# A change to a kernel

A Trainium2 kernel in raw Bass. Each change is traced through the code before it is run; then its result is given, and at the end why.

## The inputs

From the reference program:

~~~python
kernel_name = 'mk_decoder_preln_d1_seqx_r8_0eb1ec'
~~~

The reference program's inputs, by name, type and shape:

~~~text
x: float32 [32, 56, 128]
ctx_1024: float32 [32, 1500, 128]
L0_attn_W_ih: float32 [80, 128]
L0_attn_W_hh: float32 [80, 20]
L0_attn_b_ih: float32 [80]
L0_attn_b_hh: float32 [80]
L0_attn_W_mu: float32 [3, 20]
L0_attn_b_mu: float32 [3]
L0_attn_W_sig: float32 [1, 20]
L0_attn_b_sig: float32 [1]
L0_xattn_WQ: float32 [128, 1024]
L0_xattn_WK: float32 [128, 1024]
L0_xattn_WV: float32 [128, 1024]
L0_xattn_WO: float32 [1024, 128]
L0_xattn_bO: float32 [128]
L0_ffn_W_router: float32 [128, 4]
L0_ffn_W1: float32 [4, 128, 512]
L0_ffn_b1: float32 [4, 512]
L0_ffn_Wo: float32 [512, 128]
L0_ffn_bo: float32 [128]
L0_ffn_ln_gamma: float32 [128]
L0_ffn_ln_beta: float32 [128]
~~~

## The kernel

This version passes the check below. Parts that the changes do not touch are left out, as marked.

~~~python
from contextlib import ExitStack
import concourse.bass as bass
from concourse import mybir
F32 = mybir.dt.float32
F32R = mybir.dt.float32r
I32 = mybir.dt.int32
ALU = mybir.AluOpType
ACT = mybir.ActivationFunctionType
AX = mybir.AxisListType
def decoder_layer(nc, x, ctx_1024, W_ih, W_hh, b_ih, b_hh, W_mu, b_mu, W_sig, b_sig,
                  WQ, WK, WV, WO, bO, W_router, W1, b1, Wo, bo, ln_gamma, ln_beta, out):
    B, S, D = x.shape
    L = ctx_1024.shape[1]
    PE = W_hh.shape[1]
    NB = W_mu.shape[0]
    E, _, FF = W1.shape
    DK = 64
    H = WQ.shape[1] // DK
    TOK = 2 * S
    PAIRS = B // 2
    CH = 12
    CR = L // CH
    HQ = H * S
    HALF = HQ // 2
# ... lines 25 to 30 left out
    G4 = 4
    MB = FF // 128
    GROUPS = PAIRS // G4
# ... lines 34 to 40 stand in the diff
            return stack.enter_context(nc.sbuf_tensor(name, shape, dt))
        ps = stack.enter_context(nc.psum_tensor("ps", [128, 8, 512], F32))
        score_ps = [ps[0:CR, 2 * n:2 * n + 2, 0:HALF] for n in range(2)]
        usum_ps = ps[:, 4:6, 0:HALF]
        SIDE = 6
        resid = sb("resid", [TOK, PAIRS * D])
        resid_k = resid[:].rearrange("p (k d) -> p k d", k=PAIRS)
        xnorm = sb("xnorm", [TOK, PAIRS, D])
        xT = sb("xT", [D, PAIRS, TOK])
        ident = sb("ident", [128, 128])
        ones = sb("ones", [128, 128])
        ones_r = sb("ones_r", [128, 128], F32R)
        qk_w = sb("qk_w", [D, H, D])
        vo_w = sb("vo_w", [D, H, D])
        bO_row = sb("bO_row", [1, D])
# ... lines 56 to 62 stand in the diff
        veps = sb("veps", [TOK, PAIRS])
        rstd = sb("rstd", [TOK, PAIRS])
        minus_half = sb("minus_half", [TOK, PAIRS])
        ctx_raw = [sb(f"ctx_raw{n}", [128, CH * D]) for n in range(2)]
        ctx_in = [r[0:CR, :].rearrange("p (c d) -> p c d", c=CH) for r in ctx_raw]
        ctx_hi = [sb(f"ctx_hi{n}", [CR, CH, D], F32R) for n in range(2)]
        ctx_lo = [sb(f"ctx_lo{n}", [CR, CH, D], F32R) for n in range(2)]
        ctxT_hi = [sb(f"ctxT_hi{n}", [D, L], F32R) for n in range(2)]
        ctxT_lo = [sb(f"ctxT_lo{n}", [D, L], F32R) for n in range(2)]
        q_hi = [sb(f"q_hi{n}", [D, HQ], F32R) for n in range(2)]
        q_lo = [sb(f"q_lo{n}", [D, HQ], F32R) for n in range(2)]
        p_hi = [sb(f"p_hi{n}", [CR, 2, HALF], F32R) for n in range(3)]
        p_lo = [sb(f"p_lo{n}", [CR, 2, HALF], F32R) for n in range(3)]
        max_diag = sb("max_diag", [128, HQ], F32R)
# ... lines 77 to 84 left out
        at = [0]
        def cut(size, parts=128):
            at[0] += size
            assert at[0] <= ARENA
            return arena[0:parts, at[0] - size:at[0]]
# ... lines 90 to 94 left out
        at[0] = 0
# ... lines 96 to 124 left out
        rel = cut(TOK, TOK)
        causal = cut(TOK, TOK)
# ... lines 127 to 132 stand in the diff
        wq_raw = ctx_raw[1][:, 0:H * DK]
        wk_raw = w1_sb[:].rearrange("p e f -> p (e f)")[:, 0:H * DK]
# ... lines 135 to 153 stand in the diff
            "biased_cleared lstm_w_ps lstm_w_sb "
            "ln_step ln_var rstd_done ln_done xT_ps xT_sb ones_r_made "
# ... lines 156 to 158 left out
            "turned_w turned_w_sb folded folded_sb bits_set "
# ... lines 160 to 174 stand in the diff
        CP = 4
        PC = CH // CP
        def side_work(i, k):
# ... lines 178 to 191 stand in the diff
                        count[letter] += 1
            return rows
        def bank_read(what, which, i, k):
# ... lines 195 to 201 stand in the diff
            else:
# ... lines 203 to 211 left out
        def sequence(eng, period):
            for k in range(2):
                period(0, k)
            with eng.Fori(1, PAIRS - 1) as i:
                for k in range(2):
# ... lines 217 to 222 stand in the diff
        block = stack.enter_context(nc.Block())
        @block.sync
        def _(sp):
            sp.dma_start(resid_k, x.rearrange("b s d -> (b s) d").rearrange("(k p) d -> p k d", p=TOK)).then_inc(s["x_in"], 16)
            sp.dma_start(w_in[0:4 * PE, :], W_ih).then_inc(s["lstm_w_in"], 16)
            sp.dma_start(w_hh_in[0:4 * PE, :], W_hh).then_inc(s["lstm_w_in"], 16)
            sp.dma_start(w_head_in[0:NB, :], W_mu).then_inc(s["lstm_w_in"], 16)
            sp.dma_start(w_head_in[NB:NB + 1, :], W_sig).then_inc(s["lstm_w_in"], 16)
            need(sp, "biased_cleared", 2)
            sp.dma_start(headT[PE:PE + 1, 0:NB], b_mu.rearrange("(a n) -> a n", a=1)).then_inc(s["bias_in"], 16)
            sp.dma_start(headT[PE:PE + 1, NB:NB + 1], b_sig.rearrange("(a n) -> a n", a=1)).then_inc(s["bias_in"], 16)
            sp.dma_start(whhT[PE:PE + 1, :], b_ih.rearrange("(a n) -> a n", a=1)).then_inc(s["bias_in"], 16)
            sp.dma_start(whhT[PE + 1:PE + 2, :], b_hh.rearrange("(a n) -> a n", a=1)).then_inc(s["bias_in"], 16)
            sp.dma_start(wq_raw, WQ).then_inc(s["attn_w_in"], 16)
            sp.dma_start(wk_raw, WK).then_inc(s["attn_w_in"], 16)
            sp.dma_start(wv_raw, WV).then_inc(s["attn_w_in"], 16)
            sp.dma_start(wo_raw[:], WO.rearrange("(c p) n -> p c n", p=128)).then_inc(s["attn_w_in"], 16)
            sp.dma_start(bO_row[:], bO.rearrange("(a n) -> a n", a=1)).then_inc(s["attn_w_in"], 16)
            sp.dma_start(ctx_in[0], ctx_1024[0].rearrange("(p c) d -> p c d", p=CR)).then_inc(s["ctx_in0"], 16)
# ... lines 242 to 249 stand in the diff
            out_k = out.rearrange("b s d -> (b s) d").rearrange("(k p) d -> p k d", p=TOK)
            for g in range(GROUPS):
                need(sp, "out_made", g + 1)
                sp.dma_start(out_k[:, G4 * g:G4 * g + G4, :], o_sb[:, g % 2]).then_inc(s[f"out_stored{g % 2}"], 16)
            for n in range(2):
                sp.wait_ge(s[f"out_stored{n}"], 16 * (GROUPS // 2))
        @block.gpsimd
        def _(pool):
# ... lines 258 to 264 left out
            g.memset(ident[:], 0.0).then_inc(s["identity_made"], 1)
            pool.wait_ge(s["identity_made"], 1)
            g.affine_select(out=ident[:], in_=ident[:], compare_op=ALU.not_equal, fill=1.0, base=0,
# ... lines 268 to 280 stand in the diff
            g.memset(pos[:, 1:2], -float(S)).then_inc(s["rel_made"], 1)
            pool.wait_ge(s["rel_made"], 1)
            g.affine_select(out=pos[:, 1:2], in_=pos[:, 1:2], compare_op=ALU.is_ge, fill=0.0, base=-S,
                            pattern=[[0, 1]], channel_multiplier=1).then_inc(s["rel_made"], 1)
# ... lines 285 to 287 left out
            g.affine_select(out=causal_v, in_=causal_v, compare_op=ALU.is_ge, fill=0.0, base=0,
                            pattern=[[-S, 2], [-1, S]], channel_multiplier=1).then_inc(s["causal_made"], 1)
# ... lines 290 to 295 left out
            g.affine_select(out=pick_b, in_=pick_b, compare_op=ALU.is_ge, fill=0.0, base=0,
                            pattern=[[-PAIRS, 2], [0, S]], channel_multiplier=1).then_inc(s["picks_made"], 1)
            g.affine_select(out=pick_k, in_=pick_k, compare_op=ALU.not_equal, fill=1.0, base=0,
                            pattern=[[-1, PAIRS]], channel_multiplier=1).then_inc(s["picks_made"], 1)
            pool.wait_ge(s["picks_made"], 4)
            g.affine_select(out=pick_b, in_=pick_b, compare_op=ALU.is_ge, fill=0.0, base=PAIRS - 1,
# ... lines 302 to 307 stand in the diff
                need(pool, "weighted", CH * (nb - 1))
                g.tensor_tensor(ctx_hi[k][:, chunks, :], ctx_in[k][:, chunks, :], ones[0:CR, None, :].to_broadcast((CR, PC, D)), ALU.mult).then_inc(s["ctx_hi_done"], 1)
                need(pool, "ctx_hi_done", CP * nb + part + 1)
                g.tensor_tensor(ctx_lo[k][:, chunks, :], ctx_in[k][:, chunks, :], ctx_hi[k][:, chunks, :].bitcast(F32),
                                ALU.subtract).then_inc(s["ctx_lo_done"], 1)
            for part in range(CP):
                context_halves(0, 0, part)
            for q in range(GROUPS):
# ... lines 316 to 324 stand in the diff
                    need(pool, "prob_done", CH * b + j + 1)
                    summed = prob_sum[:, :, k, :]
                    chunk = [probs[n].rearrange("p a (h q) -> p (a h) q", h=HB) for n in range(3)]
                    if j == 1:
                        if k == 0:
                            need(pool, "sums_ps", 4 * i)
                        g.tensor_tensor(summed, chunk[0], chunk[1], ALU.add).then_inc(s["prob_added"], 1)
                    else:
                        need(pool, "prob_added", (CH - 1) * b + j - 1)
# ... lines 334 to 345 stand in the diff
            pe.wait_ge(s["identity_made"], 2)
# ... lines 347 to 349 left out
            tr(ps[0:PE, 3, 256:256 + NB + 1], w_head_in[0:NB + 1, :], ident[0:NB + 1, 0:NB + 1]).then_inc(s["lstm_w_ps"], 1)
            def turn_tokens(banks, count, q):
                pe.wait_ge(s["ln_done"], GROUPS * (count - 1) + q + 1)
                for t in range(G4):
                    m = tr(ps[:, banks[q], t * TOK:(t + 1) * TOK], xnorm[:, G4 * q + t, :], ident[0:TOK, 0:TOK])
                m.then_inc(s["xT_ps"], 1)
# ... lines 356 to 395 left out
            def fold(f):
                need(pe, "turned_w_sb", f + 1)
                need(pe, "folded_sb", 2 * f)
                for n in range(2):
                    part = slice(DK * n, DK * n + DK)
# ... lines 401 to 406 stand in the diff
                    if which == 0:
# ... lines 408 to 430 left out
                elif what == "project":
# ... lines 432 to 434 left out
                    for n in range(4):
# ... lines 436 to 441 stand in the diff
                               xT[:, bass.ds(i + 1, 1), :].rearrange("p k t -> p (k t)"), start=True, stop=True)
# ... lines 443 to 527 left out
            def period(i, k):
# ... lines 529 to 537 left out
                for j in range(CH):
# ... lines 539 to 544 left out
                    for half in range(2):
                        if j or not first:
                            weigh(*behind, half)
                        beside(j, 2 + half)
            sequence(pe, period)
            for half in range(2):
                weigh(B - 1, 1, CH - 1, half)
            for n in range(4):
                if n >= 2:
                    need(pe, "recip_done", 4 * (PAIRS - 1) + n - 1)
                side("sums", n, SIDE + n % 2, PAIRS, 0)
            for n in range(4):
                if n < 2:
                    need(pe, "recip_done", 4 * (PAIRS - 1) + n + 3)
# ... lines 559 to 607 stand in the diff
            ctx_pairs = ctx_1024.rearrange("(i n) (p c) d -> n p i (c d)", n=2, p=CR)
# ... lines 609 to 613 left out
            def copy_tokens(banks, count, q):
                need(act, "xT_ps", GROUPS * (count - 1) + q + 1)
                a(xT[:, G4 * q:G4 * q + G4, :].rearrange("d k t -> d (k t)"), ps[:, banks[q], 0:GT], ACT.Copy).then_inc(s["xT_sb"], 1)
            act.wait_ge(s["lstm_w_ps"], 1)
            need(act, "biased_cleared", 2)
# ... lines 619 to 624 stand in the diff
                copy_tokens(TOKEN_BANKS[0], 1, q)
# ... lines 626 to 720 left out
            def take_u(i, k):
                need(act, "weighted", CH * (2 * i + k))
# ... lines 723 to 728 stand in the diff
                last = isinstance(i, int) and i == PAIRS - 1 and k == 1
                for j in range(CH):
# ... lines 731 to 734 left out
                    a(probs[j % 3], score_ps[j % 2], ACT.Exp, scale=SCALE).then_inc(s["prob_done"], 1)
# ... lines 736 to 746 left out
                    for what, which, bank in slot_work(i, k, j):
                        if what == "turn":
                            turned_hi(i, k, which, bank)
                        elif what == "spread":
# ... lines 751 to 776 stand in the diff
        @block.vector
        def _(dve):
            v = nc.vector
            ln_steps = [0]
            def norm_step(m):
# ... lines 782 to 809 stand in the diff
            def then(m):
# ... lines 811 to 931 left out
            def add_heads(pair, which, bank):
# ... lines 933 to 936 left out
                for n in range(4):
# ... lines 938 to 945 left out
                    else:
                        m = v.scalar_tensor_tensor(tile, product, scale, tile, ALU.mult, ALU.add)
                    m.then_inc(s["head_added"], 1)
# ... lines 949 to 954 stand in the diff
                        turned_lo(i, k, which, bank)
                    elif what == "max":
                        read_max(i, k, which, bank)
                    elif what == "sums":
# ... lines 959 to 964 stand in the diff
            query_lo(-1, 1)
            need(dve, "bO_added", 1)
            def period(i, k):
                b = 2 * i + k
                first = isinstance(i, int) and i == 0 and k == 0
                last = isinstance(i, int) and i == PAIRS - 1 and k == 1
                for j in range(CH):
# ... lines 972 to 976 left out
                    if j in DVE_HI:
                        need(dve, "prob_done", c + 1)
                        v.tensor_copy(p_hi[j % 3][:], probs[j % 3]).then_inc(s["prob_hi_dve"], 1)
                        need(dve, "prob_hi_dve", len(DVE_HI) * b + DVE_HI.index(j) + 1)
                    else:
# ... lines 982 to 987 stand in the diff
            take_u(PAIRS, 0)
            for n in range(4):
# ... lines 990 to 1021 stand in the diff
                m.then_inc(s["y_step"], 1)
# ... lines 1023 to 1041 stand in the diff
                step(m)
# ... lines 1043 to 1054 stand in the diff
def kernel(**inputs):
    import numpy as _np
# ... lines 1057 to 1069 left out
~~~

## The check

Each version is built for the chip and then run in the instruction-level simulator with its race detector on. The run must end, and the outputs must be finite and agree with the reference within bounds. A version can fail by a data race, a semaphore race, a deadlock, NaN or inf, wrong values, a read of memory that it has not written, or a refusal by the build. The simulator fills memory that was never written with NaN and refuses most reads of bytes that still belong to an earlier tile.

## Change 1, to the kernel above

~~~diff
--- before.py
+++ after.py
@@ -34,7 +34,6 @@
     GT = G4 * TOK
     U8 = 2 * G4
     ITERS = S // U8
-    ONEHOT_STEPS = 5 + 2 * (E - 1) - 1
     assert CR * CH == L and RB * 128 == HQ and PAIRS % G4 == 0 and S % U8 == 0
     with ExitStack() as stack:
         def sb(name, shape, dt=F32):
@@ -56,7 +55,9 @@
         w1_sb = sb("w1_sb", [D, E, FF])
         b1_sb = sb("b1_sb", [E, FF])
         wo_sb = sb("wo_sb", [128, MB, D])
-        rows_sb = sb("rows_sb", [1, 3, D])
+        rows_sb = sb("rows_sb", [1, 2, D])
+        bo_sb = sb("bo_sb", [D, 1])
+        pick_e = sb("pick_e", [E, E, 128], F32R)
         wr_sb = sb("wr_sb", [D, E])
         stats = sb("stats", [TOK, PAIRS, 6])
         meanvar = sb("meanvar", [TOK, PAIRS, 2])
@@ -127,6 +128,7 @@
         i_idx = cut(TOK, TOK)
         pos = cut(4, TOK)
         wsum = cut(PAIRS, TOK)
+        pick_e_in = cut(E * 128, E).rearrange("p (e c) -> p e c", e=E)
         jp1_int = cut(S, B).bitcast(I32)
         idx_int = cut(TOK, TOK).bitcast(I32)
         p_int = cut(1, TOK).bitcast(I32)
@@ -135,19 +137,26 @@
         wv_raw = w1_sb[:].rearrange("p e f -> p (e f)")[:, H * DK:2 * H * DK]
         wT_sb = sb("wT_sb", [128, 2, 3, D])
         at[0] = 0
-        experts_in = cut(2 * E * D, TOK).rearrange("p (n e d) -> p n e d", n=2, e=E)
-        expertsT = [cut(E * GT).rearrange("p (e k t) -> p e k t", e=E, k=G4) for n in range(2)]
         inter = [cut(MB * GT).rearrange("p (m t) -> p m t", m=MB) for n in range(2)]
-        onehotT = cut(PAIRS * TOK, E)
+        at[0] = 9 * HQ
+        yT_sb = [cut(GT) for n in range(2)]
+        at[0] = 11 * HQ
         seen = cut(PAIRS, TOK)
         best = cut(PAIRS, TOK)
         logits = cut(PAIRS * E, TOK).rearrange("p (k e) -> p k e", e=E)
         is_best = cut(PAIRS * E, TOK).rearrange("p (k e) -> p k e", e=E)
         onehot = cut(PAIRS * E, TOK)
         onehot_k = onehot.rearrange("p (k e) -> p k e", e=E)
-        rows_b = cut(3 * D, TOK).rearrange("p (n d) -> p n d", n=3)
+        rows_b = cut(2 * D, TOK).rearrange("p (n d) -> p n d", n=2)
         y_sb = ctx_raw[0][0:TOK, 0:2 * G4 * D].rearrange("p (n k d) -> p n k d", n=2, k=G4)
         o_sb = ctx_raw[1][0:TOK, 0:2 * G4 * D].rearrange("p (n k d) -> p n k d", n=2, k=G4)
+        w1_hi = [ctxT_hi[e // 2][:, e % 2 * FF:(e % 2 + 1) * FF] for e in range(E)]
+        w1_lo = [ctxT_lo[e // 2][:, e % 2 * FF:(e % 2 + 1) * FF] for e in range(E)]
+        b1_r = ctx_hi[0][0:E, 0:8, :].rearrange("p c d -> p (c d)").rearrange("p (n f) -> p n f", n=2)
+        onehotT = [ctx_lo[0][0:E, :, :].rearrange("p c d -> p (c d)")[:, q * GT:(q + 1) * GT] for q in range(GROUPS - 1)] + [
+            ctx_hi[0][0:E, 8:CH, :].rearrange("p c d -> p (c d)")[:, 0:GT]]
+        xT_halves = max_diag[:].rearrange("p (n t) -> p n t", n=2)
+        expert_x = [t[:].rearrange("p (n t) -> p n t", n=2) for t in (*q_hi, *q_lo)]
         s = {name: stack.enter_context(nc.semaphore("s_" + name)) for name in (
             "x_in lstm_w_in bias_in attn_w_in ffn_w_in ctx_in0 ctx_in1 out_stored0 out_stored1 "
             "identity_made ones_made minus_made indices_made rel_made causal_made picks_made zeros_made "
@@ -160,15 +169,18 @@
             "ctx_hi_done ctx_lo_done ctxT_ps ctxT_hi_done ctxT_lo_done q_ps q_staged q_hi_done q_lo_done "
             "max_ps max_read max_found diag_done spread_ps neg_done seeded scored prob_done prob_hi_done prob_hi_dve "
             "prob_lo_done prob_added weighted u_act u_dve sums_ps recip_done projected head_added x2_done "
-            "rows_ps rows_copied logit_ps onehot_step onehotT_ps onehotT_sb masked expT_ps expT_sb hid_ps hid_act "
-            "y_ps y_added y_step y_var y_pow out_made"
+            "pick_e_made pick_e_sb rows_ps rows_copied logit_ps logits_read onehot_step onehot_made onehotT_ps onehotT_sb "
+            "w1_hi_done w1_lo_done b1_hi_done b1_lo_done xT_hi_done xT_lo_done mask_ps masked expert_used hid_ps hid_act "
+            "yT_ps yT_sb y_ps y_step y_var y_pow out_made"
         ).split()}
         def need(eng, name, value):
             if not isinstance(value, int) or value > 0:
                 eng.wait_ge(s[name], value)
         PLACES = ("mmmm ssms smpm m.pm m.pm m.pm mqmm mqmm mtmq t.dd q... t...",
                   "mmm. mm.m mm.m mm.. m.m. m.m. m.tm mm.. mmt. ..dd .... t...")
-        PIECES = {"m": "max", "d": "spread", "t": "turn", "s": "sums", "p": "project", "q": "query"}
+        LAST_POWERS = (1, 2, 4)
+        LAST_PLACES = ".... .... .... .x.. .... .x.l .x.. ...l ...l .... o.o. o..."
+        PIECES = {"x": "tokens", "l": "logits", "o": "onehot", "m": "max", "d": "spread", "t": "turn", "s": "sums", "p": "project", "q": "query"}
         DVE_HI = (9, 10, 11)
         def hi_count(b, j):
             return (CH - len(DVE_HI)) * b + sum(n not in DVE_HI for n in range(j + 1))
@@ -178,14 +190,13 @@
             first = isinstance(i, int) and i == 0
             last = isinstance(i, int) and i == PAIRS - 1
             skipped = ""
-            if last and k == 1:
-                skipped += "md"
+            words = LAST_PLACES if last and k == 1 else PLACES[k]
             if last:
                 skipped += "tq"
             if first:
                 skipped += "sp"
             rows, count = [], dict.fromkeys(PIECES, 0)
-            for slot, word in enumerate(PLACES[k].split()):
+            for slot, word in enumerate(words.split()):
                 for place, letter in enumerate(word):
                     if letter != "." and letter not in skipped:
                         rows.append(((slot, place), PIECES[letter], count[letter], SIDE + len(rows) % 2))
@@ -195,7 +206,9 @@
             nb = 2 * i + k + 1
             return {"turn": ("ctxT_lo_done", MP * (nb + 1) + which + 1), "max": ("max_read", RB * MP * nb + which + 1),
                     "spread": ("neg_done", 2 * nb + which + 1), "sums": ("recip_done", 4 * (i - 1) + which + 1),
-                    "project": ("head_added", H * (i - 1) + 4 * (which + 1)), "query": ("q_staged", 4 * (i + 1) + which + 1)}[what]
+                    "project": ("head_added", H * (i - 1) + 4 * (which + 1)), "query": ("q_staged", 4 * (i + 1) + which + 1),
+                    "tokens": ("xT_sb", 2 * GROUPS + which + 1), "logits": ("logits_read", which + 1),
+                    "onehot": ("onehotT_sb", which + 1)}[what]
         def side_banks(i, k):
             if isinstance(i, int) and i == 0 and k == 0:
                 before = {SIDE + 1: ("neg_done", 1), SIDE: ("neg_done", 2)}
@@ -217,6 +230,8 @@
                     period(i, k)
             for k in range(2):
                 period(PAIRS - 1, k)
+        Y_STEPS, Y_READ = 5, 3
+        YT_BANK, Y_BANK, ROWS_BANK = 4, 5, 5
         FOLD_BANK = 4
         SELF_BANK = (4, 5, 0, 1)
         TOKEN_BANKS = ((4, 5, 6, 7), (2, 3, 4, 5), (0, 1, 2, 3))
@@ -242,8 +257,9 @@
             sp.dma_start(b1_sb[:], b1).then_inc(s["ffn_w_in"], 16)
             sp.dma_start(wo_sb[:], Wo.rearrange("(m p) n -> p m n", p=128)).then_inc(s["ffn_w_in"], 16)
             sp.dma_start(wr_sb[:], W_router).then_inc(s["ffn_w_in"], 16)
-            for n, row in enumerate((bo, ln_gamma, ln_beta)):
+            for n, row in enumerate((ln_gamma, ln_beta)):
                 sp.dma_start(rows_sb[:, n, :], row.rearrange("(a n) -> a n", a=1)).then_inc(s["ffn_w_in"], 16)
+            sp.dma_start(bo_sb[:], bo.rearrange("(d a) -> d a", a=1)).then_inc(s["ffn_w_in"], 16)
             need(sp, "turned_w", H // 2)
             sp.dma_start(ctx_in[1], ctx_1024[1].rearrange("(p c) d -> p c d", p=CR)).then_inc(s["ctx_in1"], 16)
             sp.dma_start(w1_sb[:], W1.rearrange("e h i -> h e i")).then_inc(s["ffn_w_in"], 16)
@@ -268,13 +284,13 @@
                             pattern=[[-1, 128]], channel_multiplier=1).then_inc(s["identity_made"], 1)
             g.memset(ones[:], 1.0).then_inc(s["ones_made"], 1)
             g.memset(minus_half[:], -0.5).then_inc(s["minus_made"], 1)
-            def powers(count):
-                for q in range(GROUPS):
-                    tiles = slice(G4 * q, G4 * q + G4)
-                    pool.wait_ge(s["ln_var"], GROUPS * (count - 1) + q + 1)
-                    g.tensor_tensor(rstd[:, tiles], veps[:, tiles], minus_half[:, tiles], ALU.pow).then_inc(s["rstd_done"], 1)
+            def power(count, q):
+                tiles = slice(G4 * q, G4 * q + G4)
+                pool.wait_ge(s["ln_var"], GROUPS * (count - 1) + q + 1)
+                g.tensor_tensor(rstd[:, tiles], veps[:, tiles], minus_half[:, tiles], ALU.pow).then_inc(s["rstd_done"], 1)
             pool.wait_ge(s["minus_made"], 1)
-            powers(1)
+            for q in range(GROUPS):
+                power(1, q)
             g.iota(jp1_int, [[1, S]], base=1, channel_multiplier=0).then_inc(s["indices_made"], 1)
             g.iota(idx_int.rearrange("p (b i) -> p b i", b=2), [[0, 2], [1, S]], base=0, channel_multiplier=0).then_inc(s["indices_made"], 1)
             g.iota(p_int, [[0, 1]], base=1, channel_multiplier=1).then_inc(s["indices_made"], 1)
@@ -302,6 +318,10 @@
                             pattern=[[PAIRS, 2], [0, S]], channel_multiplier=-1).then_inc(s["picks_made"], 1)
             g.affine_select(out=pick_k, in_=pick_k, compare_op=ALU.not_equal, fill=1.0, base=-PAIRS,
                             pattern=[[-1, PAIRS]], channel_multiplier=1).then_inc(s["picks_made"], 1)
+            g.memset(pick_e_in, 0.0).then_inc(s["pick_e_made"], 1)
+            pool.wait_ge(s["pick_e_made"], 1)
+            g.affine_select(out=pick_e_in, in_=pick_e_in, compare_op=ALU.not_equal, fill=1.0, base=0,
+                            pattern=[[-1, E], [0, 128]], channel_multiplier=1).then_inc(s["pick_e_made"], 1)
             def context_halves(i, k, part):
                 nb, chunks = 2 * i + k, slice(PC * part, PC * part + PC)
                 need(pool, f"ctx_in{k}", 16 * (i + 1))
@@ -316,9 +336,15 @@
                 tiles = slice(G4 * q, G4 * q + G4)
                 pool.wait_ge(s["norm_in"], q + 1)
                 g.tensor_tensor(wsum[:, tiles], wsum[:, tiles], minus_half[:, tiles], ALU.pow).then_inc(s["norm_done"], 1)
-            powers(2)
+            for q in range(GROUPS):
+                power(2, q)
             need(pool, "ln_done", 2 * GROUPS)
             g.tensor_tensor(resid_k, resid_k, bO_b[:, None, :].to_broadcast((TOK, PAIRS, D)), ALU.add).then_inc(s["bO_added"], 1)
+            def expert_halves(e):
+                need(pool, "scored", CH * (B - 1 + e // 2))
+                g.tensor_tensor(w1_hi[e], w1_sb[:, e, :], ones[:, None, :].to_broadcast((128, MB, 128)), ALU.mult).then_inc(s["w1_hi_done"], 1)
+                need(pool, "w1_hi_done", e + 1)
+                g.tensor_tensor(w1_lo[e], w1_sb[:, e, :], w1_hi[e].bitcast(F32), ALU.subtract).then_inc(s["w1_lo_done"], 1)
             def period(i, k):
                 b = 2 * i + k
                 for j in range(1, CH):
@@ -334,12 +360,22 @@
                         g.tensor_tensor(summed, summed, chunk[j % 3], ALU.add).then_inc(s["prob_added"], 1)
                     if j % 2 == 0 and j // 2 <= CP and not (isinstance(i, int) and i == PAIRS - 1 and k == 1):
                         context_halves(i + k, 1 - k, j // 2 - 1)
+                    if isinstance(i, int) and i == PAIRS - 1 and k == 1:
+                        if j in LAST_POWERS:
+                            power(3, LAST_POWERS.index(j))
+                        elif j == 7:
+                            pool.wait_ge(s["ffn_w_in"], 16 * 7)
+                            expert_halves(0)
+                        elif j == 9:
+                            expert_halves(1)
             sequence(pool, period)
-            powers(3)
+            expert_halves(2)
+            expert_halves(3)
+            power(3, GROUPS - 1)
             for n in range(GROUPS):
+                tiles = slice(G4 * n, G4 * n + G4)
                 pool.wait_ge(s["y_var"], n + 1)
-                g.tensor_tensor(rstd[:, G4 * n:G4 * n + G4], veps[:, G4 * n:G4 * n + G4], minus_half[:, 0:G4],
-                                ALU.pow).then_inc(s["y_pow"], 1)
+                g.tensor_tensor(rstd[:, tiles], veps[:, tiles], minus_half[:, 0:G4], ALU.pow).then_inc(s["y_pow"], 1)
         @block.tensor
         def _(pe):
             mm, tr = nc.tensor.matmul, nc.tensor.transpose
@@ -401,6 +437,18 @@
                     mm(ps[:, FOLD_BANK + n, 0:D], wT_sb[part, f % 2, 0, :], wT_sb[part, f % 2, 1, :], start=True, stop=True)
                     m = mm(ps[:, FOLD_BANK + n, D:2 * D], wT_sb[part, f % 2, 2, :], wo_raw[part, f, :], start=True, stop=True)
                 m.then_inc(s["folded"], 1)
+            def router_logits(q, bank):
+                if q == 0:
+                    pe.wait_ge(s["ffn_w_in"], 16 * 7)
+                pe.wait_ge(s["xT_sb"], 2 * GROUPS + q + 1)
+                for t in range(G4):
+                    m = mm(ps[0:TOK, bank, t * E:(t + 1) * E], xT[:, G4 * q + t, :], wr_sb[:], start=True, stop=True)
+                m.then_inc(s["logit_ps"], 1)
+            def turn_onehot(q, bank):
+                pe.wait_ge(s["onehot_made"], GROUPS - 1 if q < GROUPS - 1 else GROUPS)
+                for t in range(G4):
+                    m = tr(ps[0:E, bank, t * TOK:(t + 1) * TOK], onehot[:, (G4 * q + t) * E:(G4 * q + t + 1) * E], ident[0:TOK, 0:TOK])
+                m.then_inc(s["onehotT_ps"], 1)
             def side(what, which, bank, i, k):
                 nk, nb = 1 - k, 2 * i + k + 1
                 if what == "turn":
@@ -436,6 +484,12 @@
                         h = 4 * which + n
                         m = mm(ps[0:TOK, bank, n * D:(n + 1) * D], u_sum[:, h].rearrange("p b q -> p (b q)"), vo_w[:, h, :], start=True, stop=True)
                     m.then_inc(s["projected"], 1)
+                elif what == "tokens":
+                    turn_tokens((bank,) * GROUPS, 3, which)
+                elif what == "logits":
+                    router_logits(which, bank)
+                elif what == "onehot":
+                    turn_onehot(which, bank)
                 elif what == "query":
                     for n in range(4):
                         m = mm(ps[:, bank, n * TOK:(n + 1) * TOK], qk_w[:, 4 * which + n, :],
@@ -559,49 +613,71 @@
                 else:
                     need(pe, "head_added", H * (PAIRS - 1) + 4 * (n - 1))
                 side("project", n, SIDE + n % 2, PAIRS, 0)
-            pe.wait_ge(s["ffn_w_in"], 16 * 7)
-            mm(ps[0:TOK, 5, 0:3 * D], ones[0:1, 0:TOK], rows_sb[:].rearrange("p n d -> p (n d)"), start=True, stop=True).then_inc(s["rows_ps"], 1)
-            for q in range(GROUPS):
-                turn_tokens(TOKEN_BANKS[2], 3, q)
-            for t in range(PAIRS):
-                if t % G4 == 0:
-                    pe.wait_ge(s["xT_sb"], 8 + t // G4 + 1)
-                m = mm(ps[0:TOK, 4, t * E:(t + 1) * E], xT[:, t, :], wr_sb[:], start=True, stop=True)
-            m.then_inc(s["logit_ps"], 1)
-            pe.wait_ge(s["onehot_step"], ONEHOT_STEPS)
-            for q in range(GROUPS):
+            mm(ps[0:TOK, ROWS_BANK, 0:2 * D], ones[0:1, 0:TOK], rows_sb[:].rearrange("p n d -> p (n d)"), start=True, stop=True).then_inc(s["rows_ps"], 1)
+            def spread_mask(n, e):
+                u = E * n + e
+                if u < 2:
+                    need(pe, "head_added", H * (PAIRS - 1) + 4 * (3 + u))
+                need(pe, "masked", u - 1)
+                if e == 0:
+                    pe.wait_ge(s["onehotT_sb"], max(n + 1, GROUPS - 1))
+                mm(ps[:, SIDE + e % 2, 0:GT], pick_e[:, e, :], onehotT[n], start=True, stop=True).then_inc(s["mask_ps"], 1)
+            def hidden(n, e):
+                need(pe, "masked", E * n + e + 1)
+                if n == 0:
+                    need(pe, "w1_lo_done", e + 1)
+                for m_ in range(MB):
+                    cols, o_ps = slice(m_ * 128, (m_ + 1) * 128), ps[:, m_, 0:GT]
+                    if e == 0:
+                        need(pe, "hid_act", MB * (n - 1) + m_ + 1)
+                        for half in range(2):
+                            mm(o_ps, b1_r[:, half, cols], onehotT[n], start=(half == 0), stop=False)
+                    for w, x_half in ((w1_hi[e], 0), (w1_lo[e], 0), (w1_hi[e], 1)):
+                        last = e == E - 1 and x_half == 1
+                        m = mm(o_ps, w[:, cols], expert_x[e][:, x_half, :], start=False, stop=last)
+                    if e == E - 1:
+                        m.then_inc(s["hid_ps"], 1)
+                    elif m_ == MB - 1:
+                        m.then_inc(s["expert_used"], 1)
+            def output(n):
+                need(pe, "yT_sb", n)
+                for m_ in range(MB):
+                    need(pe, "hid_act", MB * n + m_ + 1)
+                    m = mm(ps[:, YT_BANK, 0:GT], wo_sb[:, m_, :], inter[n % 2][:, m_, :], start=(m_ == 0), stop=(m_ == MB - 1))
+                m.then_inc(s["yT_ps"], 1)
+            def turn_output(n):
+                need(pe, "yT_sb", n + 1)
+                if n:
+                    need(pe, "y_step", Y_STEPS * (n - 1) + Y_READ)
                 for t in range(G4):
-                    m = tr(ps[0:E, q, t * TOK:(t + 1) * TOK], onehot[:, (G4 * q + t) * E:(G4 * q + t + 1) * E], ident[0:TOK, 0:TOK])
-                m.then_inc(s["onehotT_ps"], 1)
-            def turn_experts(n):
-                for t in range(G4):
-                    tile = G4 * n + t
-                    need(pe, "masked", tile + 1)
-                    need(pe, "expT_sb", tile - 1)
-                    for e in range(E):
-                        m = tr(ps[:, SIDE + t % 2, e * TOK:(e + 1) * TOK], experts_in[:, t % 2, e, :], ident[0:TOK, 0:TOK])
-                    m.then_inc(s["expT_ps"], 1)
-            turn_experts(0)
-            pe.wait_ge(s["onehotT_sb"], GROUPS)
+                    m = tr(ps[0:TOK, Y_BANK, t * D:(t + 1) * D], yT_sb[n % 2][:, t * TOK:(t + 1) * TOK], ident[:])
+                m.then_inc(s["y_ps"], 1)
+            pe.wait_ge(s["b1_lo_done"], 1)
+            spread_mask(0, 0)
+            spread_mask(0, 1)
             for n in range(GROUPS):
-                if n + 1 < GROUPS:
-                    turn_experts(n + 1)
-                need(pe, "expT_sb", G4 * (n + 1))
-                for m_ in range(MB):
-                    need(pe, "hid_act", MB * (n - 1) + m_ + 1)
-                    o_ps, cols = ps[:, m_, 0:GT], slice(m_ * 128, (m_ + 1) * 128)
-                    mm(o_ps, b1_sb[:, cols], onehotT[:, n * GT:(n + 1) * GT], start=True, stop=False)
-                    for e in range(E):
-                        m = mm(o_ps, w1_sb[:, e, cols], expertsT[n % 2][:, e].rearrange("p k t -> p (k t)"), start=False, stop=(e == E - 1))
-                    m.then_inc(s["hid_ps"], 1)
-                need(pe, "y_added", n - 1)
-                for t in range(G4):
-                    for m_ in range(MB):
-                        if t == 0:
-                            need(pe, "hid_act", MB * n + m_ + 1)
-                        m = mm(ps[0:TOK, 4 + n % 2, t * D:(t + 1) * D], inter[n % 2][:, m_, t * TOK:(t + 1) * TOK], wo_sb[:, m_, :],
-                               start=(m_ == 0), stop=(m_ == MB - 1))
-                m.then_inc(s["y_ps"], 1)
+                for e in range(E):
+                    hidden(n, e)
+                    u = E * n + e + 2
+                    if u < E * GROUPS:
+                        spread_mask(u // E, u % E)
+                    if n == 0 and e == 2:
+                        turn_tokens((YT_BANK,) * GROUPS, 3, GROUPS - 1)
+                    if n == 1 and e == 0:
+                        pe.wait_ge(s["rows_copied"], 1)
+                        router_logits(GROUPS - 1, ROWS_BANK)
+                    if n == 1 and e == 2:
+                        turn_onehot(GROUPS - 1, YT_BANK)
+                if n == 1:
+                    pe.wait_ge(s["onehotT_sb"], GROUPS)
+                    pe.wait_ge(s["logits_read"], GROUPS)
+                    output(0)
+                elif n > 1:
+                    turn_output(n - 2)
+                    output(n - 1)
+            turn_output(GROUPS - 2)
+            output(GROUPS - 1)
+            turn_output(GROUPS - 1)
         @block.scalar
         def _(act):
             a = nc.scalar.activation
@@ -619,6 +695,8 @@
             a(wihT, ps[:, 3, 0:4 * PE], ACT.Copy).then_inc(s["lstm_w_sb"], 1)
             a(whhT[0:PE, :], ps[0:PE, 3, 128:128 + 4 * PE], ACT.Copy).then_inc(s["lstm_w_sb"], 1)
             a(headT[0:PE, :], ps[0:PE, 3, 256:256 + NB + 1], ACT.Copy).then_inc(s["lstm_w_sb"], 1)
+            act.wait_ge(s["pick_e_made"], 2)
+            a(pick_e[:], pick_e_in, ACT.Copy).then_inc(s["pick_e_sb"], 1)
             act.wait_ge(s["ones_made"], 1)
             a(ones_r[:], ones[:], ACT.Copy).then_inc(s["ones_r_made"], 1)
             for q in range(GROUPS):
@@ -723,6 +801,9 @@
                 if k == 1:
                     need(act, "projected", 4 * i)
                 a(u_sum[:, 0:HB, 1 - k, :], usum_ps[:, 0, :].rearrange("p (h q) -> p h q", h=HB), ACT.Copy).then_inc(s["u_act"], 1)
+            def copy_onehot(q, bank):
+                need(act, "onehotT_ps", q + 1)
+                a(onehotT[q], ps[0:E, bank, 0:GT], ACT.Copy).then_inc(s["onehotT_sb"], 1)
             def period(i, k):
                 b = 2 * i + k
                 first = isinstance(i, int) and i == 0 and k == 0
@@ -751,26 +832,31 @@
                             negate_max(i, k, which, bank)
                         elif what == "query":
                             stage_query(i, which, bank)
+                        elif what == "tokens":
+                            copy_tokens((bank,) * GROUPS, 3, which)
+                        elif what == "onehot":
+                            copy_onehot(which, bank)
+                    if last and j == 6:
+                        act.wait_ge(s["ffn_w_in"], 16 * 7)
+                        need(act, "weighted", CH * (B - 1))
+                        a(b1_r[:, 0, :], b1_sb[:], ACT.Copy).then_inc(s["b1_hi_done"], 1)
                     if j == CH - 1 and not (isinstance(i, int) and i == PAIRS - 1):
                         query_hi(i, k)
             sequence(act, period)
             take_u(PAIRS, 0)
-            for q in range(GROUPS):
-                copy_tokens(TOKEN_BANKS[2], 3, q)
-            for q in range(GROUPS):
-                need(act, "onehotT_ps", q + 1)
-                a(onehotT[:, q * GT:(q + 1) * GT], ps[0:E, q, 0:GT], ACT.Copy).then_inc(s["onehotT_sb"], 1)
-            def copy_experts(n):
-                need(act, "hid_ps", MB * (n - 1))
-                for t in range(G4):
-                    need(act, "expT_ps", G4 * n + t + 1)
-                    a(expertsT[n % 2][:, :, t, :], ps[:, SIDE + t % 2, 0:E * TOK].rearrange("p (e t) -> p e t", e=E),
-                      ACT.Copy).then_inc(s["expT_sb"], 1)
-            copy_experts(0)
+            def group_halves(n):
+                need(act, "masked", E * n)
+                a(xT_halves[:, 0, :], xT[:, G4 * n:G4 * n + G4, :].rearrange("d k t -> d (k t)"), ACT.Copy).then_inc(s["xT_hi_done"], 1)
+            act.wait_ge(s["spread_ps"], 2 * B)
+            group_halves(0)
             for n in range(GROUPS):
+                if n == 0:
+                    copy_tokens((YT_BANK,) * GROUPS, 3, GROUPS - 1)
                 if n + 1 < GROUPS:
-                    copy_experts(n + 1)
-                need(act, "y_ps", n - 1)
+                    group_halves(n + 1)
+                if n == 1:
+                    copy_onehot(GROUPS - 1, YT_BANK)
+                need(act, "yT_ps", n - 1)
                 for m_ in range(MB):
                     need(act, "hid_ps", MB * n + m_ + 1)
                     a(inter[n % 2][:, m_, :], ps[:, m_, 0:GT], ACT.Gelu).then_inc(s["hid_act"], 1)
@@ -782,28 +868,28 @@
                 ln_steps[0] += 1
                 m.then_inc(s["ln_step"], 1)
                 dve.wait_ge(s["ln_step"], ln_steps[0])
+            def moments(count, q):
+                group = range(G4 * q, G4 * q + G4)
+                for t in group:
+                    m = v.bn_stats(stats[:, t, :], resid_k[:, t, :])
+                norm_step(m)
+                for t in group:
+                    m = v.bn_aggr(meanvar[:, t, :], stats[:, t, :])
+                norm_step(m)
+                v.tensor_scalar(veps[:, G4 * q:G4 * q + G4], meanvar[:, G4 * q:G4 * q + G4, 1], 1e-5, None, ALU.add).then_inc(s["ln_var"], 1)
+            def scale(count, q):
+                dve.wait_ge(s["rstd_done"], GROUPS * (count - 1) + q + 1)
+                for t in range(G4 * q, G4 * q + G4):
+                    m = v.tensor_scalar(xnorm[:, t, :], resid_k[:, t, :], meanvar[:, t, 0:1], rstd[:, t:t + 1], ALU.subtract, ALU.mult)
+                m.then_inc(s["ln_done"], 1)
             def layer_norm(count, before=None):
-                def moments(q):
+                for q in range(GROUPS):
                     if before:
                         before(q)
-                    group = range(G4 * q, G4 * q + G4)
-                    for t in group:
-                        m = v.bn_stats(stats[:, t, :], resid_k[:, t, :])
-                    norm_step(m)
-                    for t in group:
-                        m = v.bn_aggr(meanvar[:, t, :], stats[:, t, :])
-                    norm_step(m)
-                    v.tensor_scalar(veps[:, G4 * q:G4 * q + G4], meanvar[:, G4 * q:G4 * q + G4, 1], 1e-5, None, ALU.add).then_inc(s["ln_var"], 1)
-                def scale(q):
-                    dve.wait_ge(s["rstd_done"], GROUPS * (count - 1) + q + 1)
-                    for t in range(G4 * q, G4 * q + G4):
-                        m = v.tensor_scalar(xnorm[:, t, :], resid_k[:, t, :], meanvar[:, t, 0:1], rstd[:, t:t + 1], ALU.subtract, ALU.mult)
-                    m.then_inc(s["ln_done"], 1)
-                moments(0)
-                for q in range(1, GROUPS):
-                    moments(q)
-                    scale(q - 1)
-                scale(GROUPS - 1)
+                    moments(count, q)
+                    if q:
+                        scale(count, q - 1)
+                scale(count, GROUPS - 1)
             dve.wait_ge(s["x_in"], 16)
             layer_norm(1)
             gauss_count = [0]
@@ -949,6 +1035,39 @@
                 if which == 3:
                     need(dve, "head_added", H * (pair + 1))
                     v.tensor_tensor(tile, tile, odd_heads[:], ALU.add).then_inc(s["x2_done"], 1)
+            route_count = [0]
+            def route(m):
+                route_count[0] += 1
+                m.then_inc(s["onehot_step"], 1)
+                dve.wait_ge(s["onehot_step"], route_count[0])
+            def choose_experts(lo, hi):
+                x, k = slice(lo, hi), hi - lo
+                dve.wait_ge(s["logits_read"], hi // G4)
+                route(v.tensor_reduce(best[:, x], logits[:, x, :], AX.X, ALU.max))
+                route(v.tensor_tensor(is_best[:, x, :], logits[:, x, :], best[:, x, None].to_broadcast((TOK, k, E)), ALU.is_equal))
+                v.tensor_copy(seen[:, x], is_best[:, x, 0])
+                route(v.tensor_copy(onehot_k[:, x, 0], is_best[:, x, 0]))
+                for e in range(1, E):
+                    m = v.scalar_tensor_tensor(onehot_k[:, x, e], seen[:, x], 0.5, is_best[:, x, e], ALU.is_lt, ALU.mult)
+                    if e + 1 < E:
+                        route(m)
+                        route(v.tensor_tensor(seen[:, x], seen[:, x], is_best[:, x, e], ALU.max))
+                m.then_inc(s["onehot_made"], hi // G4 - lo // G4)
+            def read_logits(q, bank):
+                dve.wait_ge(s["logit_ps"], q + 1)
+                v.tensor_copy(logits[:, G4 * q:G4 * q + G4, :].rearrange("p k e -> p (k e)"), ps[0:TOK, bank, 0:G4 * E]).then_inc(s["logits_read"], 1)
+            def beside_last_batch(j):
+                if j in (0, 1, 3):
+                    if j == 0:
+                        need(dve, "x2_done", PAIRS - 1)
+                    moments(3, (0, 1, 3).index(j))
+                elif j in (2, 4, 5):
+                    scale(3, (2, 4, 5).index(j))
+                elif j == 7:
+                    dve.wait_ge(s["b1_hi_done"], 1)
+                    v.tensor_tensor(b1_r[:, 1, :], b1_sb[:], b1_r[:, 0, :].bitcast(F32), ALU.subtract).then_inc(s["b1_lo_done"], 1)
+                elif j == 9:
+                    choose_experts(0, G4 * (GROUPS - 1))
             def side_reads(i, k, j, places):
                 for what, which, bank in slot_work(i, k, j, places):
                     if what == "turn":
@@ -959,6 +1078,8 @@
                         invert_sums(i - 1, which, bank)
                     elif what == "project":
                         add_heads(i - 1, which, bank)
+                    elif what == "logits":
+                        read_logits(which, bank)
             query_lo(-1, 0)
             for n in range(RB * MP):
                 read_max(-1, 1, n, SIDE + n % 2)
@@ -982,6 +1103,8 @@
                         need(dve, "prob_hi_done", hi_count(b, j))
                     v.tensor_tensor(p_lo[j % 3][:], probs[j % 3], p_hi[j % 3][:].bitcast(F32), ALU.subtract).then_inc(s["prob_lo_done"], 1)
                     side_reads(i, k, j, (2, 3))
+                    if last:
+                        beside_last_batch(j)
                     if j == CH - 1 and not (isinstance(i, int) and i == PAIRS - 1):
                         query_lo(i, k)
             sequence(dve, period)
@@ -990,32 +1113,20 @@
                 invert_sums(PAIRS - 1, n, SIDE + n % 2)
             for n in range(4):
                 add_heads(PAIRS - 1, n, SIDE + n % 2)
-            need(dve, "x2_done", PAIRS)
-            dve.wait_ge(s["rows_ps"], 1)
-            v.tensor_copy(rows_b.rearrange("p n d -> p (n d)"), ps[0:TOK, 5, 0:3 * D]).then_inc(s["rows_copied"], 1)
-            layer_norm(3)
-            route_count = [0]
-            def route(m):
-                route_count[0] += 1
-                m.then_inc(s["onehot_step"], 1)
-                dve.wait_ge(s["onehot_step"], route_count[0])
-            dve.wait_ge(s["logit_ps"], 1)
-            route(v.tensor_copy(logits.rearrange("p k e -> p (k e)"), ps[0:TOK, 4, 0:PAIRS * E]))
-            route(v.tensor_reduce(best, logits, AX.X, ALU.max))
-            route(v.tensor_tensor(is_best, logits, best[:, :, None].to_broadcast((TOK, PAIRS, E)), ALU.is_equal))
-            route(v.tensor_copy(seen, is_best[:, :, 0]))
-            route(v.tensor_copy(onehot_k[:, :, 0], is_best[:, :, 0]))
-            for e in range(1, E):
-                route(v.scalar_tensor_tensor(onehot_k[:, :, e], seen, 0.5, is_best[:, :, e], ALU.is_lt, ALU.mult))
-                if e + 1 < E:
-                    route(v.tensor_tensor(seen, seen, is_best[:, :, e], ALU.max))
-            assert route_count[0] == ONEHOT_STEPS
-            def mask_experts(n):
-                for t in range(G4):
-                    tile = G4 * n + t
-                    need(dve, "expT_ps", tile - 1)
-                    v.tensor_tensor(experts_in[:, t % 2], xnorm[:, tile, None, :].to_broadcast((TOK, E, D)),
-                                    onehot_k[:, tile, :, None].to_broadcast((TOK, E, D)), ALU.mult).then_inc(s["masked"], 1)
+            def low_tokens(n):
+                dve.wait_ge(s["xT_hi_done"], n + 1)
+                v.tensor_tensor(xT_halves[:, 1, :], xT[:, G4 * n:G4 * n + G4, :].rearrange("d k t -> d (k t)"),
+                                xT_halves[:, 0, :].bitcast(F32), ALU.subtract).then_inc(s["xT_lo_done"], 1)
+                dve.wait_ge(s["xT_lo_done"], n + 1)
+            def mask_tokens(n, e):
+                if e == 0:
+                    low_tokens(n)
+                dve.wait_ge(s["mask_ps"], E * n + e + 1)
+                if n and e < E - 1:
+                    dve.wait_ge(s["expert_used"], (E - 1) * (n - 1) + e + 1)
+                elif n:
+                    dve.wait_ge(s["hid_ps"], MB * n)
+                v.tensor_tensor(expert_x[e], xT_halves.bitcast(F32), ps[:, SIDE + e % 2, None, 0:GT].to_broadcast((128, 2, GT)), ALU.mult).then_inc(s["masked"], 1)
             y_count = [0]
             def step(m):
                 y_count[0] += 1
@@ -1023,19 +1134,17 @@
                 dve.wait_ge(s["y_step"], y_count[0])
             def over_t(n):
                 return rows_b[:, n, None, :].to_broadcast((TOK, G4, D))
-            dve.wait_ge(s["rows_copied"], 1)
-            mask_experts(0)
-            for n in range(GROUPS):
-                if n + 1 < GROUPS:
-                    mask_experts(n + 1)
+            def take_output(n):
+                dve.wait_ge(s["yT_ps"], n + 1)
+                need(dve, "y_ps", n - 1)
+                v.scalar_tensor_tensor(yT_sb[n % 2], ps[:, YT_BANK, 0:GT], bo_sb[:, 0:1], xT[:, G4 * n:G4 * n + G4, :].rearrange("d k t -> d (k t)"),
+                                       ALU.add, ALU.add).then_inc(s["yT_sb"], 1)
+            def finish(n):
                 tiles = slice(G4 * n, G4 * n + G4)
-                y, o = y_sb[:, n % 2], o_sb[:, n % 2]
-                need(dve, "y_ps", n + 1)
-                v.tensor_tensor(y, ps[0:TOK, 4 + n % 2, :].rearrange("p (k d) -> p k d", k=G4), xnorm[:, tiles, :], ALU.add).then_inc(s["y_added"], 1)
-                dve.wait_ge(s["y_added"], n + 1)
-                step(v.tensor_tensor(y, y, over_t(0), ALU.add))
+                y, o, y_ps = y_sb[:, n % 2], o_sb[:, n % 2], ps[0:TOK, Y_BANK, :].rearrange("p (k d) -> p k d", k=G4)
+                dve.wait_ge(s["y_ps"], n + 1)
                 for t in range(G4):
-                    m = v.bn_stats(stats[:, t, :], y[:, t, :])
+                    m = v.bn_stats(stats[:, t, :], y_ps[:, t, :])
                 step(m)
                 for t in range(G4):
                     m = v.bn_aggr(meanvar[:, t, :], stats[:, t, :])
@@ -1043,12 +1152,38 @@
                 v.tensor_scalar(veps[:, tiles], meanvar[:, 0:G4, 1], 1e-12, None, ALU.add).then_inc(s["y_var"], 1)
                 dve.wait_ge(s["y_pow"], n + 1)
                 for t in range(G4):
-                    m = v.tensor_scalar(y[:, t, :], y[:, t, :], meanvar[:, t, 0:1], rstd[:, G4 * n + t:G4 * n + t + 1], ALU.subtract, ALU.mult)
+                    m = v.tensor_scalar(y[:, t, :], y_ps[:, t, :], meanvar[:, t, 0:1], rstd[:, G4 * n + t:G4 * n + t + 1], ALU.subtract, ALU.mult)
                 step(m)
-                step(v.tensor_tensor(y, y, over_t(1), ALU.mult))
-                step(v.tensor_tensor(y, y, over_t(2), ALU.add))
+                assert y_count[0] == Y_STEPS * n + Y_READ
+                step(v.tensor_tensor(y, y, over_t(0), ALU.mult))
+                step(v.tensor_tensor(y, y, over_t(1), ALU.add))
+                assert y_count[0] == Y_STEPS * (n + 1)
                 need(dve, f"out_stored{n % 2}", 16 * (n // 2))
                 v.tensor_tensor(o, y, resid_k[:, tiles, :], ALU.add).then_inc(s["out_made"], 1)
+            dve.wait_ge(s["rows_ps"], 1)
+            v.tensor_copy(rows_b.rearrange("p n d -> p (n d)"), ps[0:TOK, ROWS_BANK, 0:2 * D]).then_inc(s["rows_copied"], 1)
+            dve.wait_ge(s["rows_copied"], 1)
+            mask_tokens(0, 0)
+            mask_tokens(0, 1)
+            need(dve, "x2_done", PAIRS)
+            moments(3, GROUPS - 1)
+            mask_tokens(0, 2)
+            scale(3, GROUPS - 1)
+            mask_tokens(0, 3)
+            mask_tokens(1, 0)
+            mask_tokens(1, 1)
+            read_logits(GROUPS - 1, ROWS_BANK)
+            choose_experts(G4 * (GROUPS - 1), PAIRS)
+            mask_tokens(1, 2)
+            mask_tokens(1, 3)
+            for n in range(2, GROUPS + 2):
+                if n < GROUPS:
+                    mask_tokens(n, 0)
+                take_output(n - 2)
+                if n < GROUPS:
+                    for e in range(1, E):
+                        mask_tokens(n, e)
+                finish(n - 2)
 _INS = ["x", "ctx_1024", "L0_attn_W_ih", "L0_attn_W_hh", "L0_attn_b_ih", "L0_attn_b_hh", "L0_attn_W_mu", "L0_attn_b_mu",
         "L0_attn_W_sig", "L0_attn_b_sig", "L0_xattn_WQ", "L0_xattn_WK", "L0_xattn_WV", "L0_xattn_WO", "L0_xattn_bO",
         "L0_ffn_W_router", "L0_ffn_W1", "L0_ffn_b1", "L0_ffn_Wo", "L0_ffn_bo", "L0_ffn_ln_gamma", "L0_ffn_ln_beta"]
~~~

### Trace

1. Hunks in order.
- The arena is re-cut: `inter` at 0, `yT_sb` at 9*HQ, router tiles from 11*HQ. `rows_sb` shrinks to two rows; `bo_sb`, `pick_e` and `pick_e_in` are new.
- `w1_hi/lo`, `b1_r`, `onehotT`, `xT_halves` and `expert_x` alias attention buffers.
- Semaphores are added and three (`expT_ps`, `expT_sb`, `y_added`) dropped. `LAST_PLACES` puts tokens, logits and onehot work into side banks 6 and 7 of the last batch.
- sync: bo is loaded as a column.
- gpsimd: `power`, `pick_e_in` and `expert_halves` are added.
- tensor: `router_logits`, `turn_onehot` and a new expert loop over banks 0-7.
- scalar: onehot copies, `b1_r`, `group_halves`.
- vector: moments and scales move into the last batch; `choose_experts`, `mask_tokens`, `take_output` and `finish` are added.

2. Sizes. The passing code's `xT_sb` base of 8 equals 2*GROUPS, so GROUPS=4, PAIRS=16, B=32. Four project pieces of four heads give H=16. PLACES holds 21 m and 3 t, so MP=3, RB=7, HQ=896, S=56, TOK=112, HALF=448, GT=448. `xT_halves` splits 896 into 2x448, which matches GT. `onehotT` 0..2 end at 1344 of 1536. `b1_r` takes 8*128=1024=2*FF with FF=512. These fit. The attention cuts of the arena are left out, so offsets 9*HQ and 11*HQ cannot be compared with them.

3. Constant count on `ffn_w_in`: before there were b1, wo, wr, three rows and w1, making 7. Now b1, wo, wr, two rows, bo and w1 also make 7. `16 * 7` still holds.

4. `pick_e_in`: memset, wait 1, select, increment to 2; scalar waits 2 and copies to `pick_e`. PE reaches it after `onehotT_sb`, incremented by the same strict FIFO scalar queue after that copy. Closed.

5. Do the last-batch norms deadlock? DVE does moments 0, 1, 2 at the ends of j=0, 1, 3. Pool powers run at j=1, 2, 4, and scales at the ends of j=2, 4, 5. PE tokens sit in slots 3, 5, 6, each after its scale. Every wait points to earlier work. Group 2 covers pairs 8..11, and `x2_done` PAIRS-1 covers pairs to 14. Closed.

6. Aliases. `b1_r` in `ctx_hi[0]` waits `weighted` CH*(B-1), so batch 30's reads are over. `w1_hi[0]` waits `scored` CH*31=372 slots' worth less batch 31, covering batch 30's use of `ctxT_hi[0]`; e=2 waits CH*32 for `ctxT_hi[1]`. `max_diag` is protected by `spread_ps` 2*B. Closed. The Pool operands are `[128, 512]` against a broadcast `(128, 4, 128)`: equal counts with unequal shapes. Whether the builder accepts this is not shown.

7. Expert loop by hand. PE issues masks (0,0) and (0,1), then hidden(0,0) and mask (0,2), hidden(0,1) and mask (0,3), hidden(0,2), tokens group 3, mask (1,0). DVE scales group 3 before mask (0,3), and Pool reaches `power(3, 3)` after the w1 halves, which wait only for `scored`. Scalar copies tokens, then `group_halves(1)` waits masked 4, which needs `mask_ps` 4, already issued. For n=1, logits of group 3 follow hidden(1,0) and the onehot turn follows hidden(1,2); DVE's choice comes before mask (1,2). `spread_mask(1,2)` is issued after hidden(1,0) and does not wait on that choice. Last trip: output(3) waits `yT_sb` 3, which take_output(2) supplies before finish(2). No cycle.

8. Output bank 5: turn_output(n) waits `y_step` 5*(n-1)+3, the third step being the last read of `y_ps`. Bank 4 is freed by `yT_sb`. Closed.

9. Side banks of the last batch, with bank `SIDE + len(rows) % 2`: x0→6, x1→7, l0→6, x2→7, l1→6, l2→7, o0→6 (slot 10), o1→7 (slot 10), o2→6 (slot 11, place 0). Inside the batch, `bank_read` names each reader; for o it is `("onehotT_sb", which + 1)`. What does the next writer of bank 6 wait for?

10. After `sequence(pe, period)`, PE does `weigh(B - 1, 1, CH - 1, half)` twice, then `side("sums", 0, 6, PAIRS, 0)`. The printed guard is `if n >= 2: need(pe, "recip_done", ...)`, so n=0 has no bank guard. Earlier the last batch had no side pieces at all: m, d, t, q were skipped and PLACES[1] has no s or p, so nothing in that batch was left unread in 6 or 7. Now bank 6 holds o2, read by scalar's `a(onehotT[2], ps[0:E, 6, 0:GT], ACT.Copy)`, whose increment takes `onehotT_sb` to 3.

11. Could another wait order it? Scalar at j=11 issues the Exp (`prob_done`), then copy_onehot(2, 6), then `take_u`. The final weigh needs p_hi and p_lo of j=11; 11 is in DVE_HI, so DVE makes both from `prob_done`, which fires before the copy. Pool's j=11 add also depends on `prob_done` only. Thus neither a `prob_added` wait nor the weigh waits imply the copy. The sums branch is left out, but it is unchanged and the final calls bypass `bank_read`; its older code has no `onehotT_sb` wait for this call. The first PE wait on `onehotT_sb` printed after o2 is in `spread_mask`, later than sums and project. The scalar increments after the copy (`u_act`) serve project, after sums.

12. Bank 7 holds o1, copied in scalar's j=10 work before Exp 11. The final weigh reaches it through `prob_done`, and scalar is strict FIFO. So sums n=1 is ordered; only bank 6 is open.

13. The two accesses are a TensorE write and a ScalarE read on bank 6, quadrant 0. The Trainium skill's PSUM page says such accesses must be guarded by bank and quadrant, as colliding reads return wrong data. Timing may usually leave the copy first, since DVE's two passes over j=11 take longer than a 448-column copy, but no semaphore orders them, and the race detector is on.

14. Weighing: the expert loop, the aliases and the later banks close. The unequal Pool shapes are a possible refusal, not established. The unordered write of sums 0 over the unread o2 in bank 6 follows from the printed waits on every run. The forecast is a data race at that bank.

Verdict before the run: it fails with a data race (chance of passing: 24 in 100).

### Result

The version failed with a data race.

~~~text
PsumBankConflict: PSUM bank conflict (core 0): PE WRITE(ps) and the earlier Activation READ(ps) both use PSUM bank 6, partitions 0-31, and nothing orders them: the earlier instruction is Activation instruction #1602 and engine PE is only synchronized with Activation instructions through #1601.
Prior Instruction I-4664 : ACT Activation wait:S[s_onehotT_ps]>=3 out=[dt.float32r@ctx_lo0_set+896:[[1536, 4], [1, 448]]] in=[dt.float32@ps_set+3072:[[4096, 4], [1, 448]], 0, 1, 0] func=ActivationFunctionType.Copy  update:S[s_onehotT_sb]++1
Current Instruction I-2985 :  PE Matmult wait:S[s_prob_added]>=352 out=[dt.float32@ps_set+3072:[[4096, 112], [1, 1]]] in=[dt.float32@ones_set:[[128, 125], [1, 1]], dt.float32@arena_set+4480:[[10752, 125], [1, 112]]] start_tensor_calc=True stop_tensor_calc=True tile_size=(128, 128) tile_position=(0, 0) 
~~~

## Trying a fix

Steps 10 to 12 found this fault. Activation #1602, the copy with `s_onehotT_ps>=3`, reads bank 6; the PE Matmult with `s_prob_added>=352` (11*32) is `side("sums", 0, ...)`. PE needs `onehotT_sb` 3 after the last `weigh` calls, which covers both side banks.

~~~diff
--- before.py
+++ after.py
@@ -604,4 +604,5 @@
             for half in range(2):
                 weigh(B - 1, 1, CH - 1, half)
+            need(pe, "onehotT_sb", GROUPS - 1)
             for n in range(4):
                 if n >= 2:
~~~

Count 3 comes with the copy that reads o2 from bank 6, and the same queue copied o1 from bank 7 before it. PE issued that onehot turn inside the last batch, and the scalar copy needs nothing from the sums, so no cycle arises. The fourth increment follows on the same engine. What remains is the later expert loop, which this run had not reached: its waits close by hand, but left-out arena offsets could hide another fault. Chance of passing: 82 in 100.

The patched version passed the check.

The run confirms that PE's wait for `onehotT_sb` 3 orders `side("sums", 0, ...)` after the copy of o2; the patch cures the fault. `LAST_PLACES` stays whole. The same wait stands ahead of the bank 7 write, which step 12 found ordered already. The pass does not prove each other hunk alone, and the patched version was not run on a chip.

## Why change 1 failed

Two engines' accesses to one PSUM bank and quadrant need an ordering, as the Trainium skill's PSUM page asks. In the passing kernel the last batch had no side pieces, so no such copy preceded sums 0.

A chip is exposed too: the PSUM page reports a collision error and wrong read data if the accesses overlap, and an early write would replace the onehot values in the columns that it writes. Whether they overlap in time is not run.

The trace in hindsight. The forecast was right; steps 9 and 10 and the conclusion of step 11 decided it.

Step 7 is false in "hidden(0,2), tokens group 3, mask (1,0)": the code issues `spread_mask(1, 0)` before `turn_tokens`. It is also false in "wait only for `scored`": `expert_halves` also waits `w1_hi_done`, and expert 0 follows an `ffn_w_in` wait. Its "Last trip: output(3)" misplaces the call: PE's last trip, n=3, calls `output(2)`, and `output(GROUPS - 1)` stands after the loop; the wait it names is right. Step 11 is false in "depends on `prob_done` only": the j=11 add also waits `prob_added`, 11 * 31 + 10 = 351.

Step 11 rested on left-out scalar lines and the left-out sums branch; the message bears out the missing order. Step 13's remark on timing was a guess. The build settles step 6's doubt about the Pool shapes. The patched version's pass supports the closings on the aliases and the later banks.

To carry over. When side work is added to the last trip of a bank-rotating loop, check that the hand-written epilogue's first write to each bank is ordered after the new read, by a wait on that read's own increment or by a chain of waits that implies it, as for bank 7 in step 12. A wait on an earlier instruction of the reader's queue does not by itself cover the read.
